# A change to a kernel

A Trainium2 kernel in raw Bass. Each change is traced through the code before it is run; then its result is given, and at the end why.

## The inputs

From the reference program:

~~~python
kernel_name = 'mk_decoder_preln_d4_seqx_r8_e74a7a'
~~~

The reference program's inputs, by name, type and shape:

~~~text
x: float32 [4, 512, 128]
ctx_1024: float32 [4, 32, 128]
mask_BxSxS2_bk0: bool [4, 512, 32]
mask_SxS2_ik1: int32 [512, 32]
L0_attn_ln1_g: float32 [128]
L0_attn_ln1_b: float32 [128]
L0_attn_wq: float32 [128, 128]
L0_attn_wk: float32 [128, 128]
L0_attn_wv: float32 [128, 128]
L0_attn_wo: float32 [128, 128]
L0_attn_ln2_g: float32 [128]
L0_attn_ln2_b: float32 [128]
L0_attn_w1: float32 [128, 512]
L0_attn_w2: float32 [512, 128]
L0_xattn_Wq: float32 [128, 128]
L0_xattn_Wkv: float32 [128, 256]
L0_xattn_Wproj: float32 [128, 128]
L0_xattn_bproj: float32 [128]
L0_ffn_gate_w: float32 [128, 8]
L0_ffn_gate_b: float32 [8]
L0_ffn_w1: float32 [8, 128, 1024]
L0_ffn_b1: float32 [8, 1024]
L0_ffn_w2: float32 [8, 512, 128]
L0_ffn_b2: float32 [8, 128]
L1_attn_rms_weight: float32 [128]
L1_attn_w_A: float32 [128, 128]
L1_attn_b_A: float32 [128]
L1_attn_w_x: float32 [128, 128]
L1_attn_w_sidegate: float32 [128, 128]
L1_attn_w_output: float32 [128, 128]
L1_attn_w_o: float32 [128, 128]
L1_xattn_Wq: float32 [128, 128]
L1_xattn_Wk: float32 [128, 128]
L1_xattn_Wv: float32 [128, 128]
L1_ffn_norm1_w: float32 [128]
L1_ffn_w1: float32 [512, 128]
L1_ffn_act_scale: float32 [1]
L1_ffn_act_bias: float32 [1]
L1_ffn_norm2_w: float32 [512]
L1_ffn_w2: float32 [128, 512]
L2_attn_qkv_w: float32 [3072, 128]
L2_attn_z_w: float32 [1024, 128]
L2_attn_b_w: float32 [8, 128]
L2_attn_a_w: float32 [8, 128]
L2_attn_conv_w: float32 [3072, 1, 4]
L2_attn_dt_bias: float32 [8]
L2_attn_A_log: float32 [8]
L2_attn_norm_w: float32 [128]
L2_attn_out_w: float32 [128, 1024]
L2_xattn_Wq: float32 [128, 128]
L2_xattn_bq: float32 [128]
L2_xattn_Wk: float32 [128, 128]
L2_xattn_bk: float32 [128]
L2_xattn_Wv: float32 [128, 128]
L2_xattn_bv: float32 [128]
L2_xattn_Wo: float32 [128, 128]
L2_xattn_bo: float32 [128]
L2_ffn_gate_w: float32 [64, 128]
L2_ffn_w_gate: float32 [64, 96, 128]
L2_ffn_w_up: float32 [64, 96, 128]
L2_ffn_w_down: float32 [64, 128, 96]
L3_attn_Wq: float32 [128, 128]
L3_attn_bq: float32 [128]
L3_attn_Wk: float32 [128, 128]
L3_attn_bk: float32 [128]
L3_attn_Wv: float32 [128, 128]
L3_attn_bv: float32 [128]
L3_attn_Wo: float32 [128, 128]
L3_attn_bo: float32 [128]
L3_attn_gamma: float32 [128]
L3_attn_beta: float32 [128]
L3_xattn_Wq: float32 [128, 128]
L3_xattn_bq: float32 [128]
L3_xattn_Wk: float32 [128, 128]
L3_xattn_bk: float32 [128]
L3_xattn_Wv: float32 [128, 128]
L3_xattn_bv: float32 [128]
L3_xattn_Wo: float32 [128, 128]
L3_xattn_bo: float32 [128]
L3_ffn_Wm: float32 [1536, 128]
L3_ffn_Wp: float32 [128, 1536]
L3_ffn_Wc1: float32 [32, 128]
L3_ffn_Wc2: float32 [1536, 32]
~~~

## The kernel

This version passes the check below. Parts that the changes do not touch are left out, as marked.

~~~python
import itertools
from contextlib import ExitStack, contextmanager
import numpy as np
import concourse.bass as bass
from concourse import mybir
ALU = mybir.AluOpType
ACT = mybir.ActivationFunctionType
AX = mybir.AxisListType
F32 = mybir.dt.float32
F32R = mybir.dt.float32r
BF16 = mybir.dt.bfloat16
I32 = mybir.dt.int32
B, S, D, M = 4, 512, 128, 32
T = B * S
P = 128
NT, TB = T // P, S // P
# ... lines 17 to 23 stand in the diff
    pass
def zero(nc):
    nc.clear_and_free_semaphores(counted)
    nc.all_engine_barrier()
    counted.clear()
@contextmanager
def stage(nc, names):
    sems = {n: nc.alloc_semaphore(f"{n}_{nc.next_id()}") for n in names.split()}
    with nc.Block() as block:
        yield block, sems
    counted.extend(sems.values())
    if len(counted) > 80:
        zero(nc)
def after(eng, sem, n):
    if n > 0:
        eng.wait_ge(sem, n)
class Chain:
    def __init__(self, eng, sem):
        self.eng, self.sem, self.n = eng, sem, 0
    def __call__(self, ins):
        self.n += 1
        ins.then_inc(self.sem, 1)
        self.eng.wait_ge(self.sem, self.n)
def sl(i, n=S):
    return slice(i * n, (i + 1) * n)
def norm(nc, k, src, dst, eps, inner=None, scaled=None, onto=None):
    with ExitStack() as mem, stage(nc, "centred squared var ln inv used ratio ln2 inv2 chain") as (block, s):
        sb = lambda n, w: mem.enter_context(nc.sbuf_tensor(f"{n}_{nc.next_id()}", [P, w], F32))
        sq, rs = sb("sq", 2 * S), sb("rs", 2 * S)
        tt = sb("tt", 2 * S) if inner else None
        xc, var = k.ps[0:4], k.ps[4:8]
        @block.tensor
        def _(pe):
            for b in range(B + 1):
                if b < B:
                    nc.tensor.matmul(xc[b][:, :], k.w["centre"], src[:, sl(b)], start=True, stop=True).then_inc(s["centred"], 1)
                if b:
                    pe.wait_ge(s["squared"], b)
                    nc.tensor.matmul(var[b - 1][:, :], k.mean, sq[:, sl((b - 1) % 2)], start=True, stop=True).then_inc(s["var"], 1)
        @block.scalar
        def _(act):
            nc.scalar.preload_act_table_set(LN_EXP)
            for b in range(B + 1):
                if b < B:
                    act.wait_ge(s["centred"], b + 1)
                    after(act, s["var"], b - 1)
                    nc.scalar.activation(sq[:, sl(b % 2)], xc[b][:, :], ACT.Square).then_inc(s["squared"], 1)
                if b:
                    c = b - 1
                    r = rs[:, sl(c % 2)]
                    act.wait_ge(s["var"], c + 1)
                    after(act, s["used"], c - 1)
                    nc.scalar.activation(r, var[c][:, :], ACT.Ln, bias=k.eps[eps]).then_inc(s["ln"], 1)
                    act.wait_ge(s["ln"], c + 1)
                    nc.scalar.activation(r, r, ACT.Exp, scale=-0.5).then_inc(s["inv"], 1)
                    if inner:
                        t = tt[:, sl(c % 2)]
                        act.wait_ge(s["ratio"], c + 1)
                        nc.scalar.activation(t, t, ACT.Ln, bias=k.eps[inner[0]]).then_inc(s["ln2"], 1)
                        act.wait_ge(s["ln2"], c + 1)
                        nc.scalar.activation(t, t, ACT.Exp, scale=-0.5).then_inc(s["inv2"], 1)
        @block.vector
        def _(dve):
            link = Chain(dve, s["chain"])
            for c in range(B):
                r, t = rs[:, sl(c % 2)], tt[:, sl(c % 2)] if inner else None
                dve.wait_ge(s["inv"], c + 1)
                if scaled:
                    link(nc.vector.scalar_tensor_tensor(out=r, in0=xc[c][:, :], scalar=scaled[0], in1=r, op0=ALU.mult, op1=ALU.mult))
                    if onto is None:
                        out = nc.vector.tensor_scalar(dst[:, sl(c)], r, scaled[1], None, ALU.add)
                    else:
                        out = nc.vector.scalar_tensor_tensor(out=onto[:, sl(c)], in0=r, scalar=scaled[1], in1=onto[:, sl(c)], op0=ALU.add, op1=ALU.add)
# ... lines 97 to 262 left out
def l0_lookup_mlp(nc, k, res, y, x):
    C = 4
    N = B * C
    names = "centred squared var ln inv h_ready added up rounded limited grid act down done chain"
    with ExitStack() as mem, stage(nc, names) as (block, s):
# ... lines 268 to 277 left out
        def _(pe):
# ... lines 279 to 295 left out
            for i in range(N + 4):
                if i < N:
# ... lines 298 to 310 left out
        def _(act):
# ... lines 312 to 331 left out
            for i in range(N + 1):
                if i < N:
# ... lines 334 to 344 left out
        def _(dve):
# ... lines 346 to 355 left out
            for i in range(N + 1):
                if i < N:
# ... lines 358 to 366 left out
                if i < N:
# ... lines 368 to 374 left out
def project(nc, k, jobs):
    with stage(nc, "product copied") as (block, s):
# ... lines 377 to 379 left out
        def _(pe):
            for i, (w, src, dst, bias, scale, c) in enumerate(steps):
# ... lines 382 to 384 left out
        def _(dve):
            for i, (w, src, dst, bias, scale, c) in enumerate(steps):
# ... lines 387 to 389 left out
def cross_attention(nc, k, x, y, q, pre, names, biased, mask=None, terms=(), spare=False):
# ... lines 391 to 393 left out
    sems = ("repeated k_ps k_added k_spread v_ps v_added v_spread consts zeroed masked centred squared var ln inv y_ready q_ps q_ready "
            "looked most turned m_ready scored exps sums values log rec normed proj done")
    with ExitStack() as mem, stage(nc, sems) as (block, s):
# ... lines 397 to 417 left out
        def _(pe):
# ... lines 419 to 436 left out
            def look(b):
# ... lines 438 to 450 left out
                for n, e in enumerate(put):
# ... lines 452 to 478 left out
            def add_up(b):
# ... lines 480 to 490 left out
                mm.then_inc(s["values"], 1)
# ... lines 492 to 518 left out
        def _(act):
# ... lines 520 to 546 left out
            for j in range(B + 1):
                if j < B:
                    act.wait_ge(s["scored"], j + 1)
                    after(act, s["values"], j - 1)
# ... lines 551 to 561 left out
        def _(dve):
# ... lines 563 to 582 left out
            def normalise(b):
                dve.wait_ge(s["rec"], b + 1)
                dve.wait_ge(s["values"], b + 1)
# ... lines 586 to 589 left out
                nc.vector.scalar_tensor_tensor(out=x[:, sl(b)], in0=out, scalar=bo, in1=x[:, sl(b)], op0=ALU.add, op1=ALU.add).then_inc(s["done"], 1)
            nc.vector.tensor_copy(crep[:, :].rearrange("p (b r m) -> p b r m", b=B, r=G),
                                  k.ctx.rearrange("p (b m) -> p b m", b=B).unsqueeze(2).broadcast_to([P, B, G, M])).then_inc(s["repeated"], 1)
            keys = seen[0][:, 0:P]
            dve.wait_ge(s["k_ps"], 1)
            if biased:
                keys = p[0][:, 0:P]
                nc.vector.tensor_scalar(keys, seen[0][:, 0:P], k.w[pre + "bk"], None, ALU.add).then_inc(s["k_added"], 1)
                dve.wait_ge(s["k_added"], 1)
            nc.vector.tensor_tensor(kbig[:, :].rearrange("p (b h m) -> p b h m", b=B, h=G),
                                    keys.rearrange("p (b m) -> p b m", b=B).unsqueeze(2).broadcast_to([P, B, G, M]), own, ALU.mult).then_inc(s["k_spread"], 1)
            for e, term in zip(put, terms):
                nc.vector.tensor_scalar(e[:, :].rearrange("p (h m) -> p h m", h=G), ident.unsqueeze(1).broadcast_to([P, G, M]),
                                        term, None, ALU.mult).then_inc(s["consts"], 1)
            if biased:
                nc.vector.tensor_scalar(qbias[:, :], k.w[pre + "bq"], scale, None, ALU.mult).then_inc(s["consts"], 1)
            else:
                nc.vector.tensor_copy(own4[:, :].rearrange("p (h d) -> p h d", h=G), ident[:, 0:G].unsqueeze(2).broadcast_to([P, G, HD])).then_inc(s["consts"], 1)
            scaled(0)
            nc.vector.tensor_scalar(minus[:, :].rearrange("p (h m) -> p h m", h=G), ident[:, 0:G].unsqueeze(2).broadcast_to([P, G, M]),
                                    -1.0, None, ALU.mult).then_inc(s["consts"], 1)
            vals = seen[1]
            dve.wait_ge(s["v_ps"], 1)
            if biased:
                vals = p[1][:, 0:S]
                nc.vector.tensor_tensor(vals.rearrange("p (b e) -> p b e", b=B), seen[1].rearrange("p (b e) -> p b e", b=B),
                                        k.w[pre + "bv"].unsqueeze(1).broadcast_to([P, B, P]), ALU.add).then_inc(s["v_added"], 1)
                dve.wait_ge(s["v_added"], 1)
            nc.vector.tensor_tensor(vbig[:, :].rearrange("p (n e) -> p n e", e=M), vals.rearrange("p (n e) -> p n e", e=M),
                                    pick.unsqueeze(1).broadcast_to([P, B * G, M]), ALU.mult).then_inc(s["v_spread"], 1)
            for i in range(1, B + 1):
                if i < B:
                    scaled(i)
                maximum(i - 1)
            for j in range(1, B + 2):
                if j >= 2:
                    finish(j - 2)
                if j <= B:
                    normalise(j - 1)
            dve.wait_ge(s["done"], B)
def load_big(nc, k, name):
    with nc.Block() as block:
        @block.sync
        def _(sp):
            sp.dma_start(k.big[:, 0:k.ap[name].shape[1]], k.ap[name]).then_inc(k.big_loaded, 16)
def layer1(nc, k, x, y, a):
    cross_attention(nc, k, x, y, a, "L0_xattn_", ("Wq", "Wk", "Wv", "Wproj"), False, mask=k.mask0, terms=(-2.0 ** 100,), spare=True)
def layer7(nc, k, x, y, a):
    cross_attention(nc, k, x, y, a, "L2_xattn_", ("Wq", "Wk", "Wv", "Wo"), True, mask=k.mask2, terms=(2.0 ** 93, -2.0 ** 93, -80.0))
def layer10(nc, k, x, y, a):
    load_big(nc, k, "big3")
    cross_attention(nc, k, x, y, a, "L3_xattn_", ("Wq", "Wk", "Wv", "Wo"), True)
def split_weights(nc, k, pool, s, wh, wl, J, pairs, loaded, slots):
    pool.wait_ge(k.big_loaded, loaded)
    for m in range(pairs * J):
        j = m % J
        src = k.big[:, 0:3 * J * P].rearrange("p (w j e) -> p w j e", w=3, j=J)[:, :, j, :]
        high, low = (t[:, (m % slots) * 3 * P:][:, 0:3 * P].rearrange("p (w e) -> p w e", w=3) for t in (wh, wl))
        after(pool, s["down"], 2 * (m - slots + 1))
        nc.gpsimd.tensor_copy(high, src).then_inc(s["w_high"], 1)
        pool.wait_ge(s["w_high"], m + 1)
        nc.gpsimd.tensor_tensor(low, src, high.bitcast(F32), ALU.subtract).then_inc(s["w_low"], 1)
def three(nc, out, w_, data, cur, start, stop):
    (dh, dl), (ph, pl) = data, w_
    nc.tensor.matmul(out, pl, dh[:, cur], start=start, stop=False)
    nc.tensor.matmul(out, ph, dl[:, cur], start=False, stop=False)
    return nc.tensor.matmul(out, ph, dh[:, cur], start=False, stop=stop)
def layer2(nc, k, x, y, a):
    G, C, SLOTS, FOUR, W_COLS = 8, 4, 4, 4, 12 * P + 8
    blocks = [[TB * b + i for b in group for i in range(TB)] for group in EXPERT_GROUPS]
    limits = [(len(bs) * 2 * P + G * (P - 1)) // P for bs in blocks]
    firsts = [sum(limits[:g]) for g in range(len(EXPERT_GROUPS) + 1)]
    N, NB = firsts[-1], max(len(bs) for bs in blocks)
    group_of = lambda n: max(g for g in range(len(EXPERT_GROUPS)) if firsts[g] <= n)
    turns = -(-N // FOUR)
    MIX_AT = {firsts[g + 1] + 13 + 5 * i: b for g, group in enumerate(EXPERT_GROUPS[:-1]) for i, b in enumerate(group)}
    names = ("bias_in counted numbered folded cg_ready zeroed centred squared summed rooted rs_ready logits chosen placed mapped normed exps shifted weighed "
             "positions turned laid gate up silu hidden down evicted flipped flat mixed joined done chain "
             "w_0 w_1 w_2 w_3 scattered_0 scattered_1 x_first x_in_0 x_in_1 stored_0 stored_1 stored_2 stored_3 got_0 got_1 got_2 got_3")
    rows_in, rows_out = k.sorted_rows, [nc.dram_tensor(f"results_{nc.next_id()}", (n * P, D), F32).ap() for n in limits]
    with ExitStack() as mem, stage(nc, names) as (block, s):
        sb = lambda n, w_, dt=F32: mem.enter_context(nc.sbuf_tensor(f"{n}_{nc.next_id()}", [P, w_], dt))
        cg, sq, var, b2, w8t = sb("cg", G), sb("sq", 2 * S), sb("var", NT), sb("b2", P), sb("w8t", T)
        lg, d, rank, w8, mx, tot = (sb(n, c) for n, c in (("lg", NT * G), ("d", NT * G), ("rank", NT * G), ("w8", NT * G), ("mx", NT), ("tot", NT)))
        gt, eq, sel, at = sb("gt", NB * G * G), sb("eq", NB * G * G), sb("sel", 2 * NB * G), sb("at", NB * G)
        oh = [sb("oh", (len(bs) + 1) * G) for bs in blocks]
        full, need, shift, base = sb("full", G * NB), sb("need", G), sb("shift", G * G), sb("base", G)
        whole, number, passed, expert = sb("whole", NB + max(limits), I32), sb("number", NB + max(limits)), sb("passed", max(limits) * G), sb("expert", max(limits))
        where, spot, first_row, share = sb("where", 2 * NT, I32), sb("spot", 2 * NT), sb("first_row", N, I32), sb("share", 2 * NT)
        xt, out, o = sb("xt", 2 * S), sb("out", 4 * P), sb("o", 2 * S)
        tile = lambda n: k.big[:, sl(n, P)]
        ring = lambda n: k.big[:, N * P + n % SLOTS * W_COLS:][:, 0:W_COLS]
        found = lambda t, i: k.big[:, N * P + SLOTS * W_COLS + (t * 2 + i) * P:][:, 0:P]
        sg, h = (lambda n, c: a[:, n % 2 * S + c * P:][:, 0:P]), (lambda n, c: a[:, 2 * S + n % 2 * S + c * P:][:, 0:P])
        xc, small, spots = k.ps[0:B], (k.ps[4], k.ps[7]), k.ps[5:7]
        gate_bank, up_bank, down_bank = (lambda n: k.ps[2 * (n % 2)]), (lambda n: k.ps[2 * (n % 2) + 1]), (lambda n: k.ps[5 + n % 2][:, 0:P])
        by8 = lambda m: m.rearrange("p (t e) -> p t e", e=G)
        mine = lambda m, g, w_=G: m[:, blocks[g][0] * w_:(blocks[g][-1] + 1) * w_]
        @block.sync
        def _(sp):
            def fetch(n):
                g = group_of(n)
                sp.wait_ge(s["mapped"], g + 1)
                after(sp, s["down"], n - SLOTS + 1)
                row = sp.value_load(first_row[0:1, n:n + 1], min_val=0, max_val=(G - 1) * P)
                sp.dma_start(ring(n), k.ap["experts"][bass.ds(row, P), :]).then_inc(s[f"w_{n % SLOTS}"], 16)
            def bring(g):
                sp.wait_ge(s[f"scattered_{g}"], 16 * 2 * len(blocks[g]))
                for lo, hi, loaded in ((0, FOUR, "x_first"), (FOUR, limits[0], "x_in_0")) if g == 0 else ((0, limits[g], f"x_in_{g}"),):
                    dst = k.big[:, (firsts[g] + lo) * P:(firsts[g] + hi) * P].rearrange("p (n d) -> p n d", d=D)
                    sp.dma_start(dst, rows_in[g][lo * P:hi * P, :].rearrange("(n p) d -> p n d", p=P)).then_inc(s[loaded], 16)
            sp.dma_start(b2[0:G, :], k.ap["expert_bias"]).then_inc(s["bias_in"], 16)
            sp.wait_ge(k.cleared, 16 * len(EXPERT_GROUPS))
            for n in range(SLOTS - 1):
                fetch(n)
            bring(0)
            fetch(SLOTS - 1)
            for n in range(N):
                if n == 10 and len(EXPERT_GROUPS) > 1:
                    bring(1)
                if n + SLOTS < N:
                    fetch(n + SLOTS)
                g = group_of(n)
                sp.wait_ge(s["evicted"], n + 1)
                sp.dma_start(rows_out[g][sl(n - firsts[g], P), :], out[:, sl(n % 4, P)]).then_inc(s[f"stored_{n % 4}"], 16)
        @block.gpsimd
        def _(pool):
            nc.gpsimd.iota(whole[:, 0:NB], pattern=[[P, NB]], base=0, channel_multiplier=0).then_inc(s["counted"], 1)
            nc.gpsimd.iota(whole[:, NB:], pattern=[[1, max(limits)]], base=0, channel_multiplier=0).then_inc(s["counted"], 1)
            pool.wait_ge(s["counted"], 2)
            nc.gpsimd.tensor_copy(number[:, :], whole[:, :]).then_inc(s["numbered"], 1)
            for bs, m in zip(blocks, oh):
                nc.gpsimd.memset(m[:, len(bs) * G:], 0.0).then_inc(s["zeroed"], 1)
            pool.wait_ge(k.cleared, 16 * len(EXPERT_GROUPS))
            for g, bs in enumerate(blocks):
                pool.wait_ge(s["placed"], g + 1)
                for t in bs:
                    pool.wait_ge(s["normed"], t // TB + 1)
                    for i in range(2):
                        nc.gpsimd.indirect_dma_start(out=rows_in[g], out_offset=bass.IndirectOffsetOnAxis(where[:, i * NT + t:][:, 0:1], 0), in_=y[:, sl(t, P)], in_offset=None).then_inc(s[f"scattered_{g}"], 16)
            for g, bs in enumerate(blocks):
                for slot in range(4):
                    pool.wait_ge(s[f"stored_{slot}"], 16 * len(range(slot, firsts[g + 1], 4)))
                for t in bs:
                    for i in range(2):
                        nc.gpsimd.indirect_dma_start(out=found(t, i), out_offset=None, in_=rows_out[g], in_offset=bass.IndirectOffsetOnAxis(where[:, i * NT + t:][:, 0:1], 0)).then_inc(s[f"got_{t // TB}"], 16)
        @block.tensor
        def _(pe):
            def centre(b):
                for i in range(TB):
                    mm = nc.tensor.matmul(xc[b][:, sl(i, P)], x[:, sl(TB * b + i, P)], k.w["centre"], start=True, stop=True)
                mm.then_inc(s["centred"], 1)
            def score(g):
                pe.wait_ge(s["cg_ready"], 1)
                for t in blocks[g]:
                    mm = nc.tensor.matmul(small[g][:, sl(t, G)], x[:, sl(t, P)], cg[:, :], start=True, stop=True)
                mm.then_inc(s["logits"], 1)
            def place(g):
                n = len(blocks[g])
                pe.wait_ge(s["zeroed"], g + 1)
                pe.wait_ge(s["chosen"], g + 1)
                nc.tensor.matmul(spots[g][:, 0:(n + 1) * G], k.w["key_later"], oh[g][:, :], start=True, stop=False)
                for i in range(n):
                    later = oh[g][:, sl(i, G)].unsqueeze(1).broadcast_to([P, n - i, G])
                    mm = nc.tensor.matmul(by8(spots[g][:, (i + 1) * G:(n + 1) * G]), k.ones, later, start=False, stop=i == n - 1)
                mm.then_inc(s["positions"], 1)
            def turn(q):
                after(pe, s["laid"], q)
                for n in range(FOUR * q, min(FOUR * q + FOUR, N)):
                    pe.wait_ge(s["x_first" if n < FOUR else f"x_in_{group_of(n)}"], 16)
                    mm = nc.tensor.transpose(k.ps[4][:, sl(n % FOUR, P)], tile(n), k.ident)
                mm.then_inc(s["turned"], 1)
            def inner(n):
                q = n // FOUR
                pe.wait_ge(s["laid"], q + 1)
                pe.wait_ge(s[f"w_{n % SLOTS}"], 16 * (n // SLOTS + 1))
                rows = xt[:, q % 2 * S + n % FOUR * P:][:, 0:P]
                after(pe, s["silu"], C * (n - 1))
                for c in range(C):
                    mm = nc.tensor.matmul(gate_bank(n)[:, sl(c, P)], ring(n)[:, sl(c, P)], rows, start=True, stop=True)
                mm.then_inc(s["gate"], 1)
                after(pe, s["hidden"], C * (n - 1))
                for c in range(C):
                    mm = nc.tensor.matmul(up_bank(n)[:, sl(c, P)], ring(n)[:, sl(C + c, P)], rows, start=True, stop=True)
                mm.then_inc(s["up"], 1)
            def down(n):
                pe.wait_ge(s["hidden"], C * (n + 1))
                after(pe, s["evicted"], n - 1)
                for c in range(C):
                    mm = nc.tensor.matmul(down_bank(n), h(n, c), ring(n)[:, sl(2 * C + c, P)], start=c == 0, stop=c == C - 1)
                mm.then_inc(s["down"], 1)
            def flip(b):
                pe.wait_ge(s["weighed"], [b in group for group in EXPERT_GROUPS].index(True) + 1)
                after(pe, s["flat"], b)
                for i in range(TB):
                    mm = nc.tensor.transpose(k.ps[7][0:G, sl(i, P)], w8[:, sl(TB * b + i, G)], k.ident)
                mm.then_inc(s["flipped"], 1)
            def join(b):
                pe.wait_ge(s["mixed"], b + 1)
                pe.wait_ge(s["flat"], B)
                pe.wait_ge(s["bias_in"], 16)
                after(pe, s["done"], b)
                nc.tensor.matmul(k.ps[7], b2[0:G, :], w8t[0:G, sl(b)], start=True, stop=False)
                for i in range(TB):
                    mm = nc.tensor.matmul(k.ps[7][:, sl(i, P)], o[:, b % 2 * S + i * P:][:, 0:P], k.ident, start=False, stop=i == TB - 1)
                mm.then_inc(s["joined"], 1)
            nc.tensor.matmul(k.ps[7][:, 0:G], k.w["centre"], k.w["L0_ffn_gate_w"], start=True, stop=True).then_inc(s["folded"], 1)
            for g, group in enumerate(EXPERT_GROUPS):
                for b in group:
                    centre(b)
                score(g)
            for g in range(len(EXPERT_GROUPS)):
                place(g)
            pe.wait_ge(s["placed"], len(EXPERT_GROUPS))
            pe.wait_ge(s["normed"], B)
            turn(0)
            for n in range(N + 1):
                if n % FOUR == 1 and n // FOUR + 1 < turns:
                    turn(n // FOUR + 1)
                if n < N:
                    inner(n)
                if n:
                    down(n - 1)
                if n in (2, 4, 6, 8):
                    flip(n // 2 - 1)
                if n - 1 in MIX_AT:
                    join(MIX_AT[n - 1])
            for b in EXPERT_GROUPS[-1]:
                join(b)
        @block.scalar
        def _(act):
            def square(b):
                act.wait_ge(s["centred"], b + 1)
                after(act, s["summed"], b - 1)
                nc.scalar.activation(sq[:, sl(b % 2)], xc[b], ACT.Square).then_inc(s["squared"], 1)
            def invert(g):
                r = mine(var, g, 1)
                act.wait_ge(s["summed"], EXPERT_GROUPS[g][-1] + 1)
                nc.scalar.activation(r, r, ACT.Ln, scale=1.0 / D, bias=k.eps[1e-5]).then_inc(s["rooted"], 1)
                act.wait_ge(s["rooted"], g + 1)
                nc.scalar.activation(r, r, ACT.Exp, scale=-0.5).then_inc(s["rs_ready"], 1)
            def exponents(g):
                act.wait_ge(s["shifted"], g + 1)
                nc.scalar.activation(mine(d, g, G), mine(d, g, G), ACT.Exp).then_inc(s["exps"], 1)
            def lay(q):
                act.wait_ge(s["turned"], q + 1)
                n = min(FOUR, N - FOUR * q) * P
                nc.scalar.activation(xt[:, q % 2 * S:][:, 0:n], k.ps[4][:, 0:n], ACT.Copy).then_inc(s["laid"], 1)
            def flat(b):
                act.wait_ge(s["flipped"], b + 1)
                nc.scalar.activation(w8t[0:G, sl(b)], k.ps[7][0:G, :], ACT.Copy).then_inc(s["flat"], 1)
            nc.scalar.preload_act_table_set(LN_EXP)
            act.wait_ge(s["folded"], 1)
            nc.scalar.activation(cg[:, :], k.ps[7][:, 0:G], ACT.Copy).then_inc(s["cg_ready"], 1)
            for g, group in enumerate(EXPERT_GROUPS):
                for b in group:
                    square(b)
                invert(g)
            for g in range(len(EXPERT_GROUPS)):
                exponents(g)
            lay(0)
            for n in range(N):
                if n % FOUR == 1 and n // FOUR + 1 < turns:
                    lay(n // FOUR + 1)
                if n in (3, 5, 7, 9):
                    flat((n - 3) // 2)
                act.wait_ge(s[f"w_{n % SLOTS}"], 16 * (n // SLOTS + 1))
                after(act, s["hidden"], C * (n - 1))
                act.wait_ge(s["gate"], n + 1)
                for c in range(C):
                    nc.scalar.activation(sg(n, c), gate_bank(n)[:, sl(c, P)], ACT.Silu, bias=ring(n)[:, 12 * P + C + c:][:, 0:1]).then_inc(s["silu"], 1)
        @block.vector
        def _(dve):
            link = Chain(dve, s["chain"])
            def sum_squares(b):
                dve.wait_ge(s["squared"], b + 1)
                nc.vector.tensor_reduce(var[:, sl(b, TB)], sq[:, sl(b % 2)].rearrange("p (t d) -> p t d", d=D), AX.X, ALU.add).then_inc(s["summed"], 1)
            def choose(g):
                n = len(blocks[g])
                wide = [P, n, G, G]
                logit, r = by8(mine(lg, g)), mine(var, g, 1)
                dve.wait_ge(s["logits"], g + 1)
                dve.wait_ge(s["rs_ready"], g + 1)
                link(nc.vector.tensor_tensor(logit, by8(mine(small[g], g)), r.unsqueeze(2).broadcast_to([P, n, G]), ALU.mult))
                link(nc.vector.tensor_tensor(logit, logit, k.w["L0_ffn_gate_b"].unsqueeze(1).broadcast_to([P, n, G]), ALU.add))
                this, other = logit.unsqueeze(3).broadcast_to(wide), logit.unsqueeze(2).broadcast_to(wide)
                before = k.w["before8"].rearrange("p (i j) -> p i j", j=G).unsqueeze(1).broadcast_to(wide)
                pair4 = lambda m: m[:, 0:n * G * G].rearrange("p (t i j) -> p t i j", i=G, j=G)
                nc.vector.tensor_tensor(pair4(gt), other, this, ALU.is_gt)
                link(nc.vector.tensor_tensor(pair4(eq), other, this, ALU.is_equal))
                link(nc.vector.tensor_tensor(pair4(eq), pair4(eq), before, ALU.mult))
                link(nc.vector.tensor_tensor(gt[:, 0:n * G * G], gt[:, 0:n * G * G], eq[:, 0:n * G * G], ALU.add))
                link(nc.vector.tensor_reduce(mine(rank, g), gt[:, 0:n * G * G].rearrange("p (a j) -> p a j", j=G), AX.X, ALU.add))
                nc.vector.tensor_scalar(oh[g][:, 0:n * G], mine(rank, g), 2.0, None, ALU.is_lt).then_inc(s["chosen"], 1)
            def normed(b):
                rs = var[:, sl(b, TB)].unsqueeze(2).broadcast_to([P, TB, D])
                tokens = lambda m: m.rearrange("p (t d) -> p t d", d=D)
                nc.vector.tensor_tensor(tokens(y[:, sl(b)]), tokens(xc[b]), rs, ALU.mult).then_inc(s["normed"], 1)
            def pick(dst, g, values):
                n = len(blocks[g])
                half = lambda i: sel[:, i * n * G:(i + 1) * n * G]
                for i in range(2):
                    ins = nc.vector.scalar_tensor_tensor(out=half(i), in0=mine(rank, g), scalar=float(i), in1=values, op0=ALU.is_equal, op1=ALU.mult)
# ... lines 893 to 896 left out
            def locate(g):
                n, lim = len(blocks[g]), limits[g]
                counts = spots[g][:, n * G:(n + 1) * G]
                square8 = lambda m: m[:, :].rearrange("p (i j) -> p i j", j=G)
                if g == 0:
                    dve.wait_ge(s["numbered"], 1)
                dve.wait_ge(s["positions"], g + 1)
                begun = full[:, :].rearrange("p (e n) -> p e n", e=G)
                link(nc.vector.tensor_tensor(begun, counts.unsqueeze(2).broadcast_to([P, G, NB]), number[:, 0:NB].unsqueeze(1).broadcast_to([P, G, NB]), ALU.is_gt))
                link(nc.vector.tensor_reduce(need[:, :], begun, AX.X, ALU.add))
                link(nc.vector.tensor_tensor(square8(shift), square8(k.w["before8"]), need[:, :].unsqueeze(1).broadcast_to([P, G, G]), ALU.mult))
                link(nc.vector.tensor_reduce(base[:, :], square8(shift), AX.X, ALU.add))
                tiled = base[:, :].unsqueeze(1).broadcast_to([P, n, G])
                link(nc.vector.scalar_tensor_tensor(out=by8(at[:, 0:n * G]), in0=tiled, scalar=float(P), in1=by8(spots[g][:, 0:n * G]), op0=ALU.mult, op1=ALU.add))
                link(pick(spot, g, at[:, 0:n * G]))
                lo = blocks[g][0]
                both = lambda m: m[:, :].rearrange("p (i t) -> p i t", i=2)[:, :, lo:lo + n]
                nc.vector.tensor_copy(both(where), both(spot)).then_inc(s["placed"], 1)
                starts = base[0:1, 1:G].unsqueeze(1).broadcast_to([1, lim, G - 1])
                link(nc.vector.tensor_tensor(passed[0:1, 0:lim * (G - 1)].rearrange("p (n e) -> p n e", e=G - 1), number[0:1, NB:NB + lim].unsqueeze(2).broadcast_to([1, lim, G - 1]), starts, ALU.is_ge))
                link(nc.vector.tensor_reduce(expert[0:1, 0:lim], passed[0:1, 0:lim * (G - 1)].rearrange("p (n e) -> p n e", e=G - 1), AX.X, ALU.add))
                nc.vector.tensor_scalar(first_row[0:1, firsts[g]:firsts[g] + lim], expert[0:1, 0:lim], float(P), None, ALU.mult).then_inc(s["mapped"], 1)
            def shifted(g):
                n = len(blocks[g])
                link(nc.vector.tensor_reduce(mine(mx, g, 1), by8(mine(lg, g)), AX.X, ALU.max))
                nc.vector.tensor_tensor(by8(mine(d, g)), by8(mine(lg, g)), mine(mx, g, 1).unsqueeze(2).broadcast_to([P, n, G]), ALU.subtract).then_inc(s["shifted"], 1)
            def weigh(g):
                n = len(blocks[g])
                dve.wait_ge(s["exps"], g + 1)
                link(nc.vector.scalar_tensor_tensor(out=mine(d, g), in0=mine(rank, g), scalar=2.0, in1=mine(d, g), op0=ALU.is_lt, op1=ALU.mult))
                link(nc.vector.tensor_reduce(mine(tot, g, 1), by8(mine(d, g)), AX.X, ALU.add))
                link(nc.vector.reciprocal(mine(tot, g, 1), mine(tot, g, 1)))
                nc.vector.tensor_tensor(by8(mine(w8, g)), by8(mine(d, g)), mine(tot, g, 1).unsqueeze(2).broadcast_to([P, n, G]), ALU.mult).then_inc(s["weighed"], 1)
                dve.wait_ge(s["weighed"], g + 1)
                link(pick(share, g, mine(w8, g)))
            def hidden(n):
                dve.wait_ge(s[f"w_{n % SLOTS}"], 16 * (n // SLOTS + 1))
                after(dve, s["down"], n - 1)
                dve.wait_ge(s["up"], n + 1)
                for c in range(C):
                    dve.wait_ge(s["silu"], C * n + c + 1)
                    nc.vector.scalar_tensor_tensor(out=h(n, c), in0=up_bank(n)[:, sl(c, P)], scalar=ring(n)[:, 12 * P + c:][:, 0:1], in1=sg(n, c), op0=ALU.add, op1=ALU.mult).then_inc(s["hidden"], 1)
            def evict(n):
                dve.wait_ge(s["down"], n + 1)
                after(dve, s[f"stored_{n % 4}"], 16 * (n // 4))
                nc.vector.tensor_copy(out[:, sl(n % 4, P)], down_bank(n)).then_inc(s["evicted"], 1)
            def mix(b):
                dve.wait_ge(s[f"got_{b}"], 16 * 2 * TB)
                after(dve, s["joined"], b - 1)
                for i in range(TB):
                    t = TB * b + i
                    cur = o[:, b % 2 * S + i * P:][:, 0:P]
                    link(nc.vector.tensor_scalar(cur, found(t, 0), share[:, t:t + 1], None, ALU.mult))
                    mixed = nc.vector.scalar_tensor_tensor(out=cur, in0=found(t, 1), scalar=share[:, NT + t:][:, 0:1], in1=cur, op0=ALU.mult, op1=ALU.add)
                mixed.then_inc(s["mixed"], 1)
            def add(b):
                dve.wait_ge(s["joined"], b + 1)
                nc.vector.tensor_tensor(x[:, sl(b)], x[:, sl(b)], k.ps[7], ALU.add).then_inc(s["done"], 1)
            for g, group in enumerate(EXPERT_GROUPS):
                for b in group:
                    sum_squares(b)
                choose(g)
                for b in group:
                    normed(b)
                locate(g)
            for g in range(len(EXPERT_GROUPS)):
                shifted(g)
            for g in range(len(EXPERT_GROUPS)):
                weigh(g)
            for n in range(N + 1):
                if n < N:
                    hidden(n)
                if n:
                    evict(n - 1)
                if n in MIX_AT:
                    mix(MIX_AT[n])
                if n - 2 in MIX_AT:
                    add(MIX_AT[n - 2])
            for b in EXPERT_GROUPS[-1]:
                mix(b)
            for b in EXPERT_GROUPS[-1]:
                add(b)
            dve.wait_ge(s["done"], B)
def layers_3_and_4(nc, k, x, y, a):
    sems = ("centred squared var ln inv y_ready a_ready mixed keys values kcopied vcopied gates value sig driven gated proj summed "
            "q_ps q scores shifted exps weights turned copied out done chain")
    with ExitStack() as mem, stage(nc, sems) as (block, s):
        sb = lambda n, w_, p=P: mem.enter_context(nc.sbuf_tensor(f"{n}_{nc.next_id()}", [p, w_], F32))
        sq, rs, ts, fg, sd, gt, h = ([sb(n, S) for _ in range(2)] for n in ("sq", "rs", "ts", "fg", "sd", "gt", "h"))
        kt, v, p, mx = sb("kt", B * M), sb("v", B * D, M), [sb("p", 2 * TB * M) for _ in range(2)], sb("mx", 8 * TB)
        pt = [sb("pt", S, M) for _ in range(2)]
        xc, var, gate_bank, value_bank, out_bank = k.ps[0:2], k.ps[2], k.ps[3:5], k.ps[5], k.ps[6]
        key_bank, xc_again, var_again, q_bank = k.ps[7], (*k.ps[0:2], *k.ps[3:5]), (k.ps[2], k.ps[5]), (k.ps[7], k.ps[6])
        score_bank, turn_bank, sum_bank = k.ps[0:2], (k.ps[3], k.ps[4], k.ps[2], k.ps[5]), k.ps[6:8]
        logs = lambda n: 2 * min(n, B) + max(n - B, 0)
        @block.gpsimd
        def _(pool):
            for b in range(B):
                pool.wait_ge(s["y_ready"], b + 1)
                nc.gpsimd.tensor_tensor(x[:, sl(b)], x[:, sl(b)], y[:, sl(b)], ALU.add).then_inc(s["mixed"], 1)
        @block.tensor
        def _(pe):
            def centre(n):
                after(pe, s["y_ready"], n - 1)
                nc.tensor.matmul(xc[n % 2], k.w["centre"], x[:, sl(n)], start=True, stop=True).then_inc(s["centred"], 1)
            def variance(n):
                pe.wait_ge(s["squared"], n + 1)
                after(pe, s["ln"], logs(n))
                nc.tensor.matmul(var, k.mean, sq[n % 2][:, :], start=True, stop=True).then_inc(s["var"], 1)
            def gate(b, j, name):
                g = 3 * b + j
                after(pe, s["sig"], g - 1)
                nc.tensor.matmul(gate_bank[g % 2], k.w["L1_attn_" + name], a[:, sl(b)], start=True, stop=True).then_inc(s["gates"], 1)
            def project_in(b):
                pe.wait_ge(s["a_ready"], b + 1)
                gate(b, 0, "w_output")
                after(pe, s["driven"], b)
                nc.tensor.matmul(value_bank, k.w["L1_attn_w_x"], a[:, sl(b)], start=True, stop=True).then_inc(s["value"], 1)
                gate(b, 1, "w_A")
                gate(b, 2, "w_sidegate")
            def project_out(b):
                pe.wait_ge(s["gated"], b + 1)
                if b == 0:
                    pe.wait_ge(s["vcopied"], 1)
                after(pe, s["summed"], b)
                nc.tensor.matmul(out_bank, k.w["L1_attn_w_o"], h[b % 2][:, :], start=True, stop=True).then_inc(s["proj"], 1)
            def centre_again(b):
                pe.wait_ge(s["summed"], b + 1)
                if b < 2:
                    pe.wait_ge(s["y_ready"], B - 1 + b)
                else:
                    pe.wait_ge(s["sig"], 3 * B)
                nc.tensor.matmul(xc_again[b], k.w["centre"], x[:, sl(b)], start=True, stop=True).then_inc(s["centred"], 1)
            def variance_again(b):
                pe.wait_ge(s["squared"], B + b + 1)
                pe.wait_ge(s["driven"], B)
                pe.wait_ge(s["ln"], logs(B + b - 1))
                nc.tensor.matmul(var_again[b % 2], k.mean, sq[b % 2][:, :], start=True, stop=True).then_inc(s["var"], 1)
            def queries(b):
                pe.wait_ge(s["y_ready"], B + b + 1)
                pe.wait_ge(s["summed"], B)
                pe.wait_ge(s["kcopied"], 1)
                after(pe, s["q"], b - 1)
                nc.tensor.matmul(q_bank[b % 2], k.w["L1_xattn_Wq"], y[:, sl(b)], start=True, stop=True).then_inc(s["q_ps"], 1)
            def scores(b):
                pe.wait_ge(s["q"], b + 1)
                pe.wait_ge(s["y_ready"], B + 2)
                for t in range(TB):
                    mm = nc.tensor.matmul(score_bank[b // 2][:, sl(b % 2 * TB + t, M)], a[:, sl(b * TB + t, P)], kt[:, sl(b, M)], start=True, stop=True)
                mm.then_inc(s["scores"], 1)
            def turn(b):
                pe.wait_ge(s["weights"], b // 2 + 1)
                pe.wait_ge(s["y_ready"], 2 * B)
                for t in range(TB):
                    mm = nc.tensor.transpose(turn_bank[b][0:M, sl(t, P)], p[b // 2][:, sl(b % 2 * TB + t, M)], k.ident)
                mm.then_inc(s["turned"], 1)
            def outputs(b):
                pe.wait_ge(s["copied"], b + 1)
# ... lines 1055 to 1062 left out
            mm.then_inc(s["values"], 1)
# ... lines 1064 to 1100 left out
        def _(act):
# ... lines 1102 to 1114 left out
            def sigmoids(b):
                after(act, s["gated"], b - 1)
                for j, (dst, bias) in enumerate(((sd, 0.0), (fg, k.w["L1_attn_b_A"]), (gt, 0.0))):
# ... lines 1118 to 1145 left out
            act.wait_ge(s["values"], 1)
# ... lines 1147 to 1198 left out
            def add(b):
                dve.wait_ge(s["proj"], b + 1)
                dve.wait_ge(s["mixed"], b + 1)
                nc.vector.tensor_tensor(x[:, sl(b)], x[:, sl(b)], out_bank, ALU.add).then_inc(s["summed"], 1)
# ... lines 1203 to 1244 left out
def layer5(nc, k, x, y, a):
    F, C, U, TU = 512, 4, NT // 2, 2
# ... lines 1247 to 1250 left out
    with ExitStack() as mem, stage(nc, names) as (block, s):
# ... lines 1252 to 1333 left out
        def _(act):
# ... lines 1335 to 1357 left out
            for j, w in enumerate((w1, w2)):
# ... lines 1359 to 1487 left out
def layer8(nc, k, x, y, a):
    G, F, PAIRS, R, LAG = 64, 96, B // 2, 3, 3
# ... lines 1490 to 1493 left out
    N = len(units)
    names = ("centred squared var ln inv y_ready y_high y_low w_high w_low gate up silu even odd h high low down done logits shifted exps turned stored chain rep_0 rep_1 rep_2")
    table = nc.dram_tensor(f"routing_{nc.next_id()}", (G, T), F32).ap()
    with ExitStack() as mem, stage(nc, names) as (block, s):
# ... lines 1498 to 1513 left out
        loads, last = [0] * R, []
        for q in range(N // 2):
            loads[q % R] += len(rows_of(q % J))
            last.append(16 * loads[q % R])
        @block.sync
        def _(sp):
# ... lines 1520 to 1526 left out
            for q in range(N // 2):
# ... lines 1528 to 1537 left out
        def _(pool):
# ... lines 1539 to 1549 left out
            for m in range(N // 2):
                n = 2 * m + 1
                pool.wait_ge(s["silu"], n + 1)
                pool.wait_ge(s[f"rep_{m % R}"], last[m])
                nc.gpsimd.tensor_tensor(spread_(m), spread_(m), spread(n), ALU.mult).then_inc(s["odd"], 1)
                if m + 2 < N // 2:
                    split(m + 2)
        @block.tensor
        def _(pe):
# ... lines 1559 to 1580 left out
            for n in range(N + LAG):
                if n < N:
# ... lines 1583 to 1601 left out
        def _(act):
# ... lines 1603 to 1633 left out
            for n in range(N + 1):
                if n < N:
# ... lines 1636 to 1646 left out
        def _(dve):
# ... lines 1648 to 1715 left out
            for m in range(N // 2):
                dve.wait_ge(s["silu"], 2 * m + 1)
                dve.wait_ge(s[f"rep_{m % R}"], last[m])
# ... lines 1719 to 1733 left out
            rest(N - 1)
# ... lines 1735 to 1758 left out
def delta_rule(nc, k, x, y, bufs, g, beta, nbeta, gam, ngam, rest, tot, HH):
# ... lines 1760 to 1764 left out
    two = lambda phase, *at_: [(slot, phase, n) for n, slot in enumerate(at_)]
# ... lines 1766 to 1776 left out
    with stage(nc, names) as (block, s):
# ... lines 1778 to 1908 left out
        def _(pe):
# ... lines 1910 to 1938 left out
            for m, n in early:
# ... lines 1940 to 1947 left out
                if m == 11:
                    pe.wait_ge(s["g_ready"], 1)
                    for j, w_ in enumerate((k.w["upto"], k.w["after"], k.ones)):
# ... lines 1951 to 2095 left out
        def _(act):
# ... lines 2097 to 2129 left out
            for m, n in early:
# ... lines 2131 to 2141 left out
                if m == 11:
                    act.wait_ge(s["sums"], 1)
                    for j, dst in enumerate((gam, rest, tot)):
# ... lines 2145 to 2238 left out
                    link(nc.vector.tensor_copy(after_r, k.w["after"]))
# ... lines 2240 to 2328 left out
def causal_attention(nc, k, x, y, a):
# ... lines 2330 to 2337 left out
    with ExitStack() as mem, stage(nc, names) as (block, s):
# ... lines 2339 to 2382 left out
        def _(pe):
# ... lines 2384 to 2407 left out
            def look(b, n):
# ... lines 2409 to 2417 left out
                for c, j in enumerate(js):
# ... lines 2419 to 2441 left out
            def values(u):
                b, m = divmod(u, UNITS)
                j, c = divmod(m, TB)
                w = (TB - c) * P
                pe.wait_ge(s["kept"], 2 * (u + 1))
                if m % 8 == 0:
                    after(pe, s["copied"], u // 8)
                if m == 0:
                    pe.wait_ge(s["v_spread"], b + 1)
                for g in range(GROUPS):
                    mm = nc.tensor.matmul(k.ps[6][sl(g, 32), c * P:], vj[b % 2][:, c * S + (4 * g + j) * 32:][:, 0:32], pt[u % KEEP][:, g * S:][:, 0:w],
                                          start=m % 8 == 0, stop=m % 8 == 7, tile_position=(0, 32 * g))
                mm.then_inc(s["summed"], 1)
# ... lines 2455 to 2485 left out
            for u in range(B * UNITS + LAG):
# ... lines 2487 to 2494 left out
                if 0 <= u - LAG < B * UNITS:
                    values(u - LAG)
# ... lines 2497 to 2674 left out
def layer11(nc, k, x, y, a):
    F, R, K, CAND, ROUNDS = 1536, 32, 512, 32, 6
    C, FEW = F // P, K // P
    wm, wp = k.big[:, 0:F], k.big[:, F:2 * F]
    per_step = "up act down out pooled r_ps r scores shifted exps counts reached turned count total decided".split()
    with ExitStack() as mem:
# ... lines 2681 to 2841 left out
        def map_pe(pe, s, blocks):
            N = B * blocks
# ... lines 2844 to 2849 left out
            for n in range(N):
# ... lines 2851 to 2854 left out
            down(N - 1)
# ... lines 2856 to 2980 left out
def program(nc, ap, out, cols, first, last):
    counted.clear()
    with ExitStack() as mem:
# ... lines 2984 to 2996 left out
        k.eps = {e: k.w["eps"][:, i:i + 1] for i, e in enumerate(EPSILONS)}
# ... lines 2998 to 3002 left out
        k.sorted_rows = [nc.dram_tensor(f"sorted_{n}", (SORTED * P, D), F32).ap() for n in range(len(EXPERT_GROUPS))]
# ... lines 3004 to 3030 left out
        for n in range(first, last):
# ... lines 3032 to 3114 left out
def layout(inputs):
# ... lines 3116 to 3139 left out
    pack = np.concatenate([v.astype(np.float32) for v in parts.values()], axis=1)
# ... lines 3141 to 3153 left out
~~~

## The check

Each version is built for the chip and then run in the instruction-level simulator with its race detector on. The run must end, and the outputs must be finite and agree with the reference within bounds. A version can fail by a data race, a semaphore race, a deadlock, NaN or inf, wrong values, a read of memory that it has not written, or a refusal by the build. The simulator fills memory that was never written with NaN and refuses most reads of bytes that still belong to an earlier tile. The race detector takes semaphore waits and drains, with what follows from them, as order. Queue order serves between TensorE's matmuls and transposes, except in the row-tile case below; on another engine it does not order a compute instruction's write after an earlier compute instruction's read, whatever the distance. It also counts as data races, when nothing orders them, two engines on one PSUM bank and 32-partition quadrant, reads included; two matmuls from different row tiles of one tiling mode into one bank and quadrant; and two Pool instructions in which different Q7 cores both read or both write the same 16 partitions, the cores being counted from each operand's start partition. A wait on an engine's compute instruction covers its earlier compute instructions. Most reads of SBUF or PSUM bytes last written under another tensor's name are refused, padding included.

## Change 1, to the kernel above

~~~diff
--- before.py
+++ after.py
@@ -17,7 +17,7 @@
 H, HD = 16, 8
 LN_EXP = "natural_log_exp_and_others"
 MAGIC = 12582912.0
-EXPERT_GROUPS = ((0, 1), (2, 3))
+EXPERT_GROUPS = ((0, 1, 2), (3,))
 SORTED = (max(len(g) for g in EXPERT_GROUPS) * 2 * S + 8 * (P - 1)) // P
 counted = []
 class Kit:
~~~

### Trace

1. The single hunk changes `EXPERT_GROUPS` from ((0, 1), (2, 3)) to ((0, 1, 2), (3,)). It alters `SORTED` and, in `layer2`, `blocks`, `limits`, `firsts`, `NB` and `MIX_AT`. Through these it touches the buffers sized by them, the group-indexed banks `small` and `spots`, and the semaphores waited on by group (`scattered_g`, `x_in_g`, `stored_*`, `mixed`, `joined`, `done`).

2. Derived numbers. `blocks` has 12 and 4 entries. `limits` is (12·256 + 1016)//128 = 31 and (4·256 + 1016)//128 = 15. So `firsts` = [0, 31, 46], N = 46 and NB = 12. N was 23 + 23 = 46 before, so `k.big`'s layout is unchanged. `SORTED` = (3072 + 1016)//128 = 31, which equals the largest limit, so `rows_in[0][lo * P:hi * P, :]` up to 31·128 fits. The lines that clear those rows are left out.

3. Do the buffers overflow? `gt` and `eq` go from 512 to 768 columns, 2048 bytes together; `sel`, `at`, `full`, `whole`, `number`, `passed` and `expert` add under 1 KiB. The two `oh` tiles are 13·8 and 5·8 columns, the same sum as 9·8 twice. The SBUF total cannot be formed from the printed lines. `spots[0]` needs 104 fp32 columns of a 512-column bank.

4. Does the front end still order itself? `square(2)` waits `summed` ≥ 1, so `sq` slot 0 is free; `square(3)` waits `summed` ≥ 2. `invert(0)` waits `summed` ≥ 3 and `sum_squares(2)` precedes `choose(0)` on the Vector queue. `normed(b)` reads `xc[b]` after `rs_ready`, which follows the squares of that group. Group 0's per-expert count is at most 1536, so `need` is at most 12, which NB = 12 covers. This part closes.

5. Is the tile stream consistent? `bring(0)` loads tiles 0..3 and 4..30; `bring(1)` at n = 10 loads 31..45. `turn(7)` takes tiles 28..31 at n = 25 and waits both `x_in_0` and `x_in_1`, both already issued. For group 0 the Pool queue waits `stored_0..3` ≥ 128, 128, 128 and 112, which are 8, 8, 8 and 7 stores over tiles 0..30. Tile 32's store needs `evicted` 33, whose evict waits `stored_0` ≥ 128, so that count is not met early. No cycle here.

6. The mixing schedule: `MIX_AT = {firsts[g + 1] + 13 + 5 * i: b ...}` over `EXPERT_GROUPS[:-1]`. With `firsts[1]` = 31 and b = 0, 1, 2 the keys are 44, 49 and 54. The old keys were 23 + 13 = 36 and 41, both inside the loop. Do 49 and 54 fall inside it now?

7. Vector loop: `for n in range(N + 1)` gives n = 0..46. At n = 44 `mix(0)` runs; at n = 46 `n - 2` = 44 gives `add(0)`. Keys 49 and 54 are never reached. The tail `for b in EXPERT_GROUPS[-1]` runs only `mix(3)` and `add(3)`. Hence `mix(1)`, `mix(2)`, `add(1)` and `add(2)` are not emitted at all.

8. Tensor loop: n = 0..46, and `n - 1 in MIX_AT` holds only at n = 45, so `join(0)`; the tail emits `join(3)`. `join(1)` and `join(2)` are absent.

9. Semaphore values at the end. `mix(0)` makes `mixed` 1; `join(0)` waits for 1 and makes `joined` 1; `add(0)` waits for 1 and makes `done` 1. Then `mix(3)` runs `after(dve, s["joined"], b - 1)`, so the Vector queue waits `joined` ≥ 2. The only other increment is in `join(3)`, which runs `pe.wait_ge(s["mixed"], b + 1)`, so the Tensor queue waits `mixed` ≥ 4. `mixed` stands at 1 and its remaining increment sits behind the Vector wait. Each waits for the other, on every schedule. Even past that, `dve.wait_ge(s["done"], B)` wants 4 and only two `add` calls exist.

10. Could the missing tokens instead give wrong values first? The outputs come after this stage, and the stage cannot end, so no comparison is reached.

11. Weighing: the cycle over `joined` and `mixed` is certain. A shortage of SBUF from about 3 KiB of growth, or something in the unprinted clearing, is only possible. No race showed in the paths leading there. The forecast is a hang in `layer2` after the last tile.

Verdict before the run: it deadlocks (chance of passing: 2 in 100).

### Result

The version deadlocked.

~~~text
DeadlockException: Deadlock detected!
simulate(): machine quiescent with 14 timeline(s) still parked — deadlock:
  Core 0: PE waits for DVE, DVE waits for PE.
  The program has branches, so an instruction said to be still to come may never run.
  Core 0: PE is stuck at I-3589 (EventSemaphore, just before kernel.py:792): mixed_1456 (Sem209) is 1 and must be >= 4. DVE I-4766 (TensorScalarPtr, kernel.py:950) would add 1, but comes 7 instructions after I-4755, where DVE is stuck.
  Cor
~~~

## Trying a fix

Steps 6 to 9 found it: PE at I-3589 is `join(3)` wanting `mixed` 4 with 1 present; I-4766 is in `mix(3)`, behind I-4755, its wait for `joined` 2. The repair moves the `MIX_AT` keys from 44, 49, 54 to 36, 40, 44, so every block is emitted in order.

~~~diff
--- before.py
+++ after.py
@@ -663,5 +663,5 @@
     group_of = lambda n: max(g for g in range(len(EXPERT_GROUPS)) if firsts[g] <= n)
     turns = -(-N // FOUR)
-    MIX_AT = {firsts[g + 1] + 13 + 5 * i: b for g, group in enumerate(EXPERT_GROUPS[:-1]) for i, b in enumerate(group)}
+    MIX_AT = {firsts[g + 1] + 5 + 4 * i: b for g, group in enumerate(EXPERT_GROUPS[:-1]) for i, b in enumerate(group)}
     names = ("bias_in counted numbered folded cg_ready zeroed centred squared summed rooted rs_ready logits chosen placed mapped normed exps shifted weighed "
              "positions turned laid gate up silu hidden down evicted flipped flat mixed joined done chain "
~~~

The last `mix`, `join` and `add` fall at n = 44, 45 and 46, inside both loops. Tile 30 is evicted at n = 31, before `mix(0)` waits for its gathers, so no new cycle arises. `mixed`, `joined` and `done` each reach 4. The build already accepted the space. The risk left is a later fault that the deadlock hid, such as the unprinted clearing of 31 tiles of rows; it looks small. Chance of passing: 88 in 100.

The patched version passed the check.

The run confirms that keys 36, 40 and 44 cure the deadlock and that no later fault was hidden; the patched version was not run on a chip. The forecast's "last" holds only within the loops: block 3 comes in the tails. The printed part of the message does not name the wait at I-4755; `joined` 2 comes from the code. The first mix now has 5 tiles of lead instead of 13. No bound ties `MIX_AT` to N.

## Why change 1 failed

The deciding rule is that a wait whose increments are never issued cannot end. It comes from the code: a key of `MIX_AT` takes full effect only if `mix`, `join` and `add` all find it inside their loops, so no key may exceed N - 2 = 44. Before the change the keys 36 and 41 kept to that bound. A chip would hang too: the Trainium skill's page on debugging hangs names unsatisfiable semaphore waits as a cause.

The trace in hindsight. The forecast was right. Steps 6 to 9 decided it, and they hold. Recounted and holding as well: limits 31 and 15, N = 46, the `stored` totals 128, 128, 128 and 112, and growth of 2048 plus 896 bytes. Step 2 on clearing the rows and step 3 on the SBUF total rested on left-out lines. The first result settles that the build finds space, since simulation reached the deadlock. The patched version's pass shows that the clearing serves 31 tiles as well.

To carry over. When a grouping constant changes, recompute every hand-placed schedule key derived from it and check that each falls inside the loop that looks it up, on every engine. Then count each block's increments against the final waits.
